# A change to a kernel

A Trainium2 kernel in Tile. Each change is traced through the code before it is run; then its result is given, and at the end why.

## The inputs

From the reference program:

~~~python
kernel_name = 'mk_macaron_d1_jaxref_r4_484ca6'
~~~

The reference program's inputs, by name, type and shape:

~~~text
L0_attn_x: float32 [32, 512, 256]
L0_attn_Wq: float32 [256, 256]
L0_attn_Wk: float32 [256, 256]
L0_attn_Wv: float32 [256, 256]
L0_attn_Wf: float32 [256, 256]
L0_attn_g_norm_w: float32 [64]
L0_attn_Wo: float32 [256, 256]
L0_ffn_m1: float32 [256, 64]
L0_ffn_m2: float32 [64, 16, 64]
L0_ffn_mb: float32 [16, 64]
L0_ffn_w1: float32 [256, 16, 64]
L0_ffn_w2: float32 [64, 16, 256]
L0_ffn_b2: float32 [256]
~~~

## The kernel

This version passes the check below. Parts that the changes do not touch are left out, as marked.

~~~python
from contextlib import ExitStack
import concourse.bass as bass
import concourse.tile as tile
from concourse import mybir
from concourse._compat import with_exitstack
F32 = mybir.dt.float32
F32R = mybir.dt.float32r
BF16 = mybir.dt.bfloat16
I32 = mybir.dt.int32
AF = mybir.ActivationFunctionType
ALU = mybir.AluOpType
AX = mybir.AxisListType
PSUM = bass.MemoryType.PSUM
P = 128
LN_EPS = 1e-5
NORM_EPS = 1e-5
ROUND = 1.5 * 2.0**14
ROUND2 = 1.5 * 2.0**24
BIG = 2.0**120
F_MAX = 2.0**36
E_MAX = 2.0**98
NLV = 7
SF = 0
SE = NLV + 1
NSLOT = NLV + 2
def _tables():
# ... lines 27 to 57 left out
    }
def _late(ap, lv):
    names = "abc"[: len(ap.shape) - 1]
    outer = " ".join(names)
    h = 1 if lv == 0 else 1 << (lv - 1)
    v = ap.rearrange(f"{outer} (n u h) -> {outer} n u h", u=2, h=h)
    idx = tuple([slice(None)] * (len(names) + 1) + [0 if lv == 0 else 1])
    return v[idx]
class _Engine:
    def __init__(self, plan, name, real):
        self.plan, self.name, self.real = plan, name, real
    def __getattr__(self, method):
        def record(*args, **kw):
            self.plan.record(self.name, method, getattr(self.real, method), args, kw)
        return record
class Plan:
    ACROSS = {"tensor": 197.0, "vector": 150.0, "scalar": 170.0, "gpsimd": 130.0, "sync": 2000.0}
    WITHIN = {"tensor": 0.0, "vector": 127.0, "scalar": 143.0, "gpsimd": 130.0, "sync": 2000.0}
    DMA_BYTES = 180.0
    def __init__(self, nc):
        self.ops = []
        self.preds = []
        self.rank = []
        self.touched = {}
        self.users = {}
        self.heads = {}
        self.slots = {}
        self.at = None
        for name in ("tensor", "vector", "scalar", "gpsimd", "sync"):
            setattr(self, name, _Engine(self, name, getattr(nc, name)))
    @staticmethod
    def free_range(ap):
        dims = list(ap.ap)
        row = dims[0][0]
        first = ap.offset % row if row else ap.offset
        return first, first + sum(abs(s) * (n - 1) for s, n in dims[1:])
    @staticmethod
    def width(ap):
        n = 1
        for k in list(ap.shape)[1:]:
            n *= k
        return n
    def cost(self, engine, method, out, ins, kw, accum):
        if engine == "sync":
            sb = [a for a in [out, *ins] if a.space == bass.MemoryType.SB][0]
            size = 2 if sb.dtype == BF16 else 4
            return max(650.0, self.width(sb) * list(sb.shape)[0] * size / self.DMA_BYTES)
        if method in ("memset", "preload_act_table_set"):
            return 200.0
        n = max(self.width(a) for a in [out, *ins] if a is not None)
        in_psum = any(a.space == PSUM for a in [out, *ins])
        ptrs = sum(self.width(a) == 1 for a in ins) + accum
        if engine == "tensor":
            k = self.width(out)
            if method == "transpose":
                return 110.0
            if out.dtype == F32 and ins[0].dtype == F32:
                if list(out.shape)[0] > 64:
                    return max(212.0, k * 4 / 2.4 + 5)
                return k * 4 / 4.8 + 38
            return max(100.0 if ins[0].dtype == F32R else 56.0, k / 2.4 + 2.5)
        if engine == "vector":
            if method in ("tensor_copy", "tensor_scalar", "tensor_scalar_mul") and not in_psum:
                return n / 1.92 + 50 + 50 * ptrs
            return n / 0.96 + 68
        if engine == "scalar":
            return n / 1.2 + (51 if in_psum else 93) + 93 * ptrs
        if method == "tensor_scalar":
            return n * 0.85 + 100
        return n * 2.1 + 90
    def record(self, engine, method, call, args, kw):
# ... lines 129 to 143 left out
        for ap, writes in [(a, False) for a in ins] + [(a, True) for a in outs]:
            if ap.space not in (PSUM, bass.MemoryType.SB):
                continue
            t = ap.tensor.name
            lo, hi = (0, 1 << 30) if ap.space == PSUM else self.free_range(ap)
            if t not in self.touched:
                self.touched[t] = []
                self.users[t] = set()
# ... lines 152 to 175 left out
        for (_, bufs), tiles in self.slots.items():
# ... lines 177 to 231 left out
    def issue(self, tc):
        with tc.manual_schedule():
            for i in self.order():
                _, call, args, kw, _ = self.ops[i]
                call(*args, **kw)
# ... lines 237 to 260 left out
):
    nc = plan = Plan(tc.nc)
    NB, T, DM = x.shape
    H, DK = 4, 64
    NP = H // 2
    NCH = T // P
    KC = DM // P
    D1, D2 = mb.shape
    FF = D1 * D2
    NFC = FF // P
    DL = m1.shape[1]
    TU = 2 * P
    NU = T // TU
    G = 512 // D2
    def bc(ap, axis, n):
        a = ap.unsqueeze(axis)
        shape = list(a.shape)
        shape[axis] = n
        return a.to_broadcast(shape)
    cp = ctx.enter_context(tc.tile_pool(name="const", bufs=1))
    fast = ctx.enter_context(ExitStack())
    def pool(stack, name, bufs=1, psum=False):
        if psum:
            return stack.enter_context(tc.tile_pool(name=name, bufs=bufs, space=PSUM))
        return stack.enter_context(tc.tile_pool(name=name, bufs=bufs))
    fp, sp, kp = (pool(fast, n) for n in ("ffn", "seq", "chunk"))
    ps_m, ps_f, ps_a, ps_s = (
        pool(fast, n, k, True) for n, k in (("ps_m", 2), ("ps_f", 3), ("ps_a", 2), ("ps_s", 1))
    )
    xs = {}
    def load_x(b):
        t = sp.tile([P, NCH, DM], F32, tag="x", name=f"x_{b}", bufs=4)
        nc.sync.dma_start(out=t, in_=x[b].rearrange("(c p) d -> p c d", p=P))
        xs[b] = t
    def split(name, shape, src_load, tag, pool, bufs=1):
        st = pool.tile(shape, F32, tag=tag, name=f"st_{name}", bufs=bufs)
        src_load(st)
        hl = cp.tile([shape[0], 2] + shape[1:], F32R, tag=name, name=f"{name}_hl")
        nc.scalar.copy(hl[:, 0], st)
        nc.vector.tensor_sub(hl[:, 1], st, hl[:, 0])
        return hl
    ident = cp.tile([P, P], F32, tag="ident", name="ident")
    nc.sync.dma_start(out=ident, in_=ident_d)
    load_x(0)
    m1_hl = split(
        "m1", [P, KC, 2, DL],
        lambda st: [
            nc.sync.dma_start(out=st[:, :, u, :], in_=m1.rearrange("(kc p) l -> p kc l", p=P))
            for u in range(2)
        ], "xT", fp, 3,
    )
    m2_st = fp.tile([P, FF], F32, tag="hT", name="m2_st", bufs=2)
    for u in range(2):
        nc.sync.dma_start(out=m2_st[u * DL : (u + 1) * DL], in_=m2.rearrange("l a b -> l (a b)"))
    m2_a = cp.tile([P, FF], F32R, tag="m2a", name="m2_a")
    nc.scalar.copy(m2_a, m2_st)
    m2_b = cp.tile([DL + 2, FF], F32R, tag="m2b", name="m2_b")
    nc.vector.tensor_sub(m2_b[0:DL], m2_st[0:DL], m2_a[0:DL])
    mb_st = fp.tile([DL + 2, FF], F32, tag="hT", name="mb_st", bufs=2)
    mb_hi = fp.tile([DL + 2, FF], F32R, tag="eqT", name="mb_hi", bufs=3)
# ... lines 321 to 324 left out
    rows = slice(DL, DL + 2)
    nc.scalar.copy(mb_hi[rows], mb_st[rows])
    sel = cp.tile([DL + 2, 1], F32, tag="sel", name="sel")
# ... lines 328 to 331 left out
    sgn = cp.tile([DL + 2, 1], F32, tag="sgn", name="sgn")
    nc.vector.tensor_scalar(sgn[rows], sel[rows], 2.0, -1.0, ALU.mult, ALU.add)
    nc.vector.tensor_scalar(m2_b[rows], m2_b[rows], sgn[rows], None, ALU.mult)
    pick_f = kp.tile([P, P], F32, tag="aw", name="pick_f", bufs=5)
    nc.sync.dma_start(out=pick_f, in_=pick_d)
    pick = cp.tile([P, P], BF16, tag="pick", name="pick")
    nc.vector.tensor_copy(pick, pick_f)
    w1_hl = split(
        "w1", [P, KC, FF],
        lambda st: nc.sync.dma_start(out=st, in_=w1.rearrange("(kc p) a b -> p kc (a b)", p=P)),
        "hT", fp, 2,
    )
    w2_v = w2.rearrange("b (c u) m -> u b c m", u=2)
    w2_hl = split(
        "w2", [P, NFC, DM],
        lambda st: [
            nc.sync.dma_start(out=st[u * D2 : (u + 1) * D2], in_=w2_v[u]) for u in range(2)
        ], "hT", fp, 2,
    )
    hb2 = cp.tile([P, DM], F32, tag="hb2", name="hb2")
    nc.sync.dma_start(out=hb2, in_=b2.unsqueeze(0).to_broadcast([P, DM]))
    nc.vector.tensor_scalar_mul(hb2, hb2, 0.5)
    def proj(w):
        return lambda st: nc.sync.dma_start(out=st, in_=w.rearrange("(kc p) e -> p kc e", p=P))
    wq_hl = split("wq", [P, KC, DM], proj(wq), "qT", sp)
    wk_hl = split("wk", [P, KC, DM], proj(wk), "kT", sp)
    def load_vf(st):
        nc.sync.dma_start(out=st[:, :, 0:DM], in_=wv.rearrange("(kc p) e -> p kc e", p=P))
        nc.sync.dma_start(out=st[:, :, DM:], in_=wf.rearrange("(kc p) e -> p kc e", p=P))
    wvf_hl = split("wvf", [P, KC, 2 * DM], load_vf, "v", sp)
    gw = cp.tile([P, 1], F32, tag="gw", name="gw")
    for u in range(2):
        nc.sync.dma_start(out=gw[u * DK : (u + 1) * DK], in_=g_norm_w.unsqueeze(1))
    def load_wo(st):
        nc.sync.dma_start(out=st, in_=wo.rearrange("(kc p) e -> p kc e", p=P))
        nc.vector.tensor_scalar(st, st, gw, None, ALU.mult)
    wo_hl = split("wo", [P, KC, DM], load_wo, "ktok", sp)
    cum_st = sp.tile([P, 4, P], F32, tag="L", name="cum_st")
    nc.sync.dma_start(out=cum_st, in_=cum_d)
    cum = cp.tile([P, 4, P], F32R, tag="cum", name="cum")
    nc.scalar.copy(cum, cum_st)
    causal = cp.tile([P, P], F32, tag="causal", name="causal")
    nc.sync.dma_start(out=causal, in_=causal_d)
    one = cp.tile([P, 1], F32, tag="one", name="one")
    nc.gpsimd.memset(one, 1.0)
    eighth = cp.tile([P, 2], F32, tag="eighth", name="eighth")
# ... lines 378 to 380 left out
    run = cp.tile([P, 8], F32, tag="run", name="run")
    nc.gpsimd.memset(run, 0.0)
    eqs, lr2s = [], []
    for n in range(2):
        t = cp.tile([P, D1, D2], BF16, tag=f"eq{n}", name=f"eq{n}")
        nc.gpsimd.memset(t.rearrange("p g d -> p (g d)"), 1.0)
        eqs.append(t)
        t = cp.tile([DL + 2, TU], F32R, tag=f"lr2{n}", name=f"lr2{n}")
        nc.gpsimd.memset(t.bitcast(F32), 1.0)
        lr2s.append(t)
    st = ps_s.tile([P, 2, NP, 2, DK], F32, tag="st", name="st")
    nc.vector.memset(st.rearrange("p i a u m -> p (i a u m)"), 0.0)
    def inv_sqrt(pool, var, n, scale, eps, name):
        v = pool.tile([P, n], F32, tag="rs_v", name=f"rsv_{name}", bufs=2)
        nc.vector.tensor_scalar(v, var, scale, eps, ALU.mult, ALU.add)
        return newton(pool, v, n, name)
    def newton(pool, v, n, name):
        y = pool.tile([P, n], F32, tag="rs_y", name=f"rsy_{name}", bufs=2)
        a = pool.tile([P, n], F32, tag="rs_a", name=f"rsa_{name}", bufs=2)
        nc.scalar.activation(y, v, AF.Ln)
        nc.scalar.activation(y, y, AF.Exp, scale=-0.5)
        nc.vector.tensor_mul(a, y, y)
        nc.vector.scalar_tensor_tensor(a, a, -0.5, v, ALU.mult, ALU.mult)
        nc.vector.scalar_tensor_tensor(y, a, 1.5, y, ALU.add, ALU.mult)
        return y
    def norm(xt, pool, name):
        st = pool.tile([P, NCH, 6], F32, tag="ln_st", name=f"st_{name}", bufs=2)
        mv = pool.tile([P, NCH, 2], F32, tag="ln_mv", name=f"mv_{name}", bufs=2)
        for c in range(NCH):
            nc.vector.bn_stats(st[:, c, :], xt[:, c, :])
            nc.vector.bn_aggr(mv[:, c, :], st[:, c, :])
        rstd = inv_sqrt(pool, mv[:, :, 1], NCH, 1.0, LN_EPS, name)
        nmr = pool.tile([P, NCH], F32, tag="ln_nmr", name=f"nmr_{name}", bufs=2)
        nc.vector.scalar_tensor_tensor(nmr, mv[:, :, 0], -1.0, rstd, ALU.mult, ALU.mult)
        return nmr, rstd
    def norm_transposed(xt, nmr, rstd, c0, hi, lo, psum, tag, name):
        pt = psum.tile([P, KC, 2, P], F32, tag=tag, name=f"pxT_{name}")
        for n in range(2):
            c = c0 + n
            xn = kp.tile([P, DM], F32, tag="xn", name=f"xn_{name}_{c}", bufs=2)
            nc.scalar.activation(
                xn, xt[:, c, :], AF.Identity, bias=nmr[:, c : c + 1], scale=rstd[:, c : c + 1]
            )
            for kc in range(KC):
                nc.tensor.transpose(pt[:, kc, n, :], xn[:, kc * P : (kc + 1) * P], ident)
        ptv = pt.rearrange("p k n t -> p k (n t)")
        nc.scalar.copy(hi, ptv)
        nc.vector.tensor_sub(lo, ptv, hi)
    def mm3(o, ws, xs_, first=True, last=True, **kw):
        n = len(ws)
        for i in range(n):
            (wh, wl), (xh, xl) = ws[i], xs_[i]
            for j, (a, b_) in enumerate(((wh, xh), (wh, xl), (wl, xh))):
                nc.tensor.matmul(
                    o, a, b_, start=(first and i == 0 and j == 0),
                    stop=(last and i == n - 1 and j == 2), **kw,
                )
    n_eq, n_lr = [0], [0]
    def ffn_a(unit):
        xt, name, u, lnorm = unit["x"], unit["name"], unit["u"], unit["norm"]
# ... lines 441 to 443 left out
        nmr, rstd = lnorm[0]
        c0 = u * 2
        nm = f"{name}_{u}"
        xT = fp.tile([P, 2, KC, TU], F32R, tag="xT", name=f"xT_{nm}", bufs=3)
        unit["xT"] = xT
        norm_transposed(xt, nmr, rstd, c0, xT[:, 0], xT[:, 1], ps_m, "ps", nm)
        nc.gpsimd.tensor_add(xt[:, c0 : c0 + 2, :], xt[:, c0 : c0 + 2, :], bc(hb2, 1, 2))
        yield 440
        pl = ps_m.tile([P, TU], F32, tag="ps", name=f"pl_{nm}")
# ... lines 453 to 457 left out
        lr = fp.tile([P, TU], F32R, tag="lr", name=f"lr_{nm}", bufs=2)
# ... lines 459 to 464 left out
        eqT = fp.tile([P, NFC, TU], BF16, tag="eqT", name=f"eqT_{nm}", bufs=3)
        unit["eqT"] = eqT
        for n in range(2):
            eq = eqs[n_eq[0] % 2]
            n_eq[0] += 1
            for hf in range(FF // 512):
                pm = ps_m.tile([P, G, D2], F32, tag="ps", name=f"pm_{nm}_{n}_{hf}")
# ... lines 472 to 476 left out
                mx = fp.tile([P, G], F32, tag="mx", name=f"mx_{nm}_{n}_{hf}", bufs=2)
# ... lines 478 to 486 left out
    def ffn_w1(unit):
        xT, eqT = unit["xT"], unit["eqT"]
        nm = f"{unit['name']}_{unit['u']}"
        hT = fp.tile([P, 2, NFC, TU], F32R, tag="hT", name=f"hT_{nm}", bufs=2)
        unit["hT"] = hT
        for f2 in range(0, NFC, 2):
            pd = ps_f.tile([P, 2, TU], F32, tag="ps", name=f"pd_{nm}_{f2}")
            for i in range(2):
                fc = f2 + i
                fcols = slice(fc * P, (fc + 1) * P)
                nc.tensor.matmul(pd[:, i, :], pick, eqT[:, fc, :], start=True, stop=False)
                mm3(
                    pd[:, i, :],
                    [(w1_hl[:, 0, kc, fcols], w1_hl[:, 1, kc, fcols]) for kc in range(KC)],
                    [(xT[:, 0, kc], xT[:, 1, kc]) for kc in range(KC)], first=False,
                )
            hi, lo = hT[:, 0, f2 : f2 + 2, :], hT[:, 1, f2 : f2 + 2, :]
            nc.scalar.activation(hi, pd, AF.Relu)
            nc.vector.scalar_tensor_tensor(lo, pd, 0.0, hi, ALU.max, ALU.subtract)
            yield 1530
    def ffn_w2(unit):
        xt, hT, c0 = unit["x"], unit["hT"], unit["u"] * 2
        nm = f"{unit['name']}_{unit['u']}"
        po = ps_f.tile([P, 2, DM], F32, tag="ps", name=f"po_{nm}")
        for n in range(2):
            tok = slice(n * P, (n + 1) * P)
            mm3(
                po[:, n, :], [(hT[:, 0, fc, tok], hT[:, 1, fc, tok]) for fc in range(NFC)],
                [(w2_hl[:, 0, fc], w2_hl[:, 1, fc]) for fc in range(NFC)],
            )
            yield 2620
        nc.vector.scalar_tensor_tensor(
            xt[:, c0 : c0 + 2, :], po, 0.5, xt[:, c0 : c0 + 2, :], ALU.mult, ALU.add
        )
        if unit["last"]:
            b = unit["b"]
            nc.sync.dma_start(
                out=out[b].rearrange("(c p) d -> p c d", p=P)[:, c0 : c0 + 2, :],
                in_=xt[:, c0 : c0 + 2, :],
            )
    def project_out(xt, o, rs, name):
        o_v = o.rearrange("p c (h e) -> p (c h) e", e=DK)
        oT = sp.tile([P, 2, KC, T], F32R, tag="X", name=f"oT_{name}")
        for u in range(NU):
            hs = slice(u * 2 * H, (u + 1) * 2 * H)
            nc.vector.tensor_tensor(o_v[:, hs], o_v[:, hs], bc(rs[:, hs], 2, DK), ALU.mult)
            pt = ps_a.tile([P, KC, 2, P], F32, tag="ps", name=f"poT_{name}_{u}")
            for n in range(2):
                for kc in range(KC):
                    nc.tensor.transpose(
                        pt[:, kc, n, :], o[:, 2 * u + n, kc * P : (kc + 1) * P], ident
                    )
            ptv = pt.rearrange("p k n t -> p k (n t)")
            tok = slice(u * TU, (u + 1) * TU)
            nc.scalar.copy(oT[:, 0, :, tok], ptv)
            nc.vector.tensor_sub(oT[:, 1, :, tok], ptv, oT[:, 0, :, tok])
            yield 440
        for u in range(NU):
            py = ps_a.tile([P, 2, DM], F32, tag="ps", name=f"py_{name}_{u}")
            for n in range(2):
                tok = slice((2 * u + n) * P, (2 * u + n + 1) * P)
                mm3(
                    py[:, n, :], [(oT[:, 0, kc, tok], oT[:, 1, kc, tok]) for kc in range(KC)],
                    [(wo_hl[:, 0, kc], wo_hl[:, 1, kc]) for kc in range(KC)],
                )
            nc.vector.tensor_add(
                xt[:, 2 * u : 2 * u + 2, :], py, xt[:, 2 * u : 2 * u + 2, :]
            )
            yield 1310
    def attention(b):
        xt = xs[b]
        nmr, rstd = norm(xt, sp, f"a{b}")
        yield 0
        X = sp.tile([P, 2, KC, T], F32R, tag="X", name=f"X_{b}")
        for u in range(NU):
            tok = slice(u * TU, (u + 1) * TU)
            norm_transposed(
                xt, nmr, rstd, 2 * u, X[:, 0, :, tok], X[:, 1, :, tok], ps_a, "ps", f"a{b}_{u}"
            )
            yield 440
        kT = sp.tile([P, NP, T], F32, tag="kT", name=f"kT_{b}")
        qT = sp.tile([P, NP, T], F32, tag="qT", name=f"qT_{b}")
        v = sp.tile([P, NCH, DM], F32, tag="v", name=f"v_{b}")
        L = sp.tile([P, NCH, DM], F32, tag="L", name=f"L_{b}")
        sums = sp.tile([P, 8], F32, tag="sums", name=f"sums_{b}", bufs=2)
        n_sum = NCH
        def project(w_hl, is_q, pr):
            cols = slice(pr * P, (pr + 1) * P)
            pp = ps_a.tile([P, T], F32, tag="ps", name=f"pqk_{b}_{pr}_{is_q}")
# ... lines 576 to 579 left out
            sg = sp.tile([P, T], F32, tag="sg", name=f"sg_{b}_{pr}_{is_q}", bufs=1)
# ... lines 581 to 587 left out
            else:
                nc.vector.tensor_mul(kT[:, pr, :], pp, sg)
        for c in range(NCH):
            pvf = ps_a.tile([P, 2 * DM], F32, tag="ps", name=f"pvf_{b}_{c}")
# ... lines 592 to 601 left out
        for pr in range(NP):
            project(wk_hl, False, pr)
            yield 1300
        for pr in range(NP):
# ... lines 606 to 608 left out
        Lhl = sp.tile([P, 2, NCH, DM], F32R, tag="X", name=f"Lhl_{b}")
# ... lines 610 to 617 left out
        ktok = sp.tile([P, NCH, DM], F32, tag="ktok", name=f"ktok_{b}")
        for c2 in range(0, NCH, 2):
            pk = ps_a.tile([P, 2, DM], F32, tag="ps", name=f"pk_{b}_{c2}")
            for c in range(2):
                for pr in range(NP):
                    nc.tensor.transpose(
                        pk[:, c, pr * P : (pr + 1) * P],
                        kT[:, pr, (c2 + c) * P : (c2 + c + 1) * P], ident,
                    )
            nc.scalar.copy(ktok[:, c2 : c2 + 2, :], pk)
            yield 440
        ep = sp.tile([P, NCH, DM], F32, tag="ep", name=f"ep_{b}")
        sd = sp.tile([P, NCH, DM], F32, tag="sd", name=f"sd_{b}")
        inner, outer = slice(1, 3), slice(0, 4, 3)
        for blocks, terms in (
            (inner, ([(1, 1)], [(0, 2)])), (outer, ([(1, 0), (3, 1)], [(0, 3), (2, 2)]))
        ):
            pc = ps_a.tile([P, 2, DM], F32, tag="ps", name=f"pc_{b}_{len(terms[0])}")
# ... lines 636 to 643 left out
            hl = sp.tile([P, 2, 2, DM], F32, tag="t1", name=f"hl_{b}_{len(terms[0])}")
# ... lines 645 to 647 left out
            for d, sign in ((e, -0.125), (g, 0.125)):
                t = sp.tile([P, 2, DM], F32, tag="sg", name=f"el_{b}_{len(terms[0])}_{sign}")
# ... lines 650 to 659 left out
        o = sp.tile([P, NCH, DM], F32, tag="t1", name=f"o_{b}")
        lsum = sp.tile([P, NCH, H], F32, tag="lsum", name=f"lsum_{b}", bufs=2)
        sts = [None]
        for c in range(NCH - 1):
# ... lines 664 to 672 left out
            t = kp.tile([P, 2, NP, P], F32, tag="sts", name=f"sts_{b}_{c}", bufs=2)
# ... lines 674 to 676 left out
        def block(c):
            tok = slice(c * P, (c + 1) * P)
            nm = f"{b}_{c}"
            def by_pairs(po_, a_, m_, q_, i_):
                for pr in range(NP):
                    if c > 0:
                        nc.tensor.matmul(
                            po_[:, pr * P : (pr + 1) * P], q_[:, pr], sts[c][:, i_, pr, :],
                            start=True, stop=False,
                        )
                    for u in range(2):
                        hc = slice((2 * pr + u) * DK, (2 * pr + u + 1) * DK)
                        for i in range(2):
                            nc.tensor.matmul(
                                po_[i * 64 : (i + 1) * 64, hc],
                                a_[u][:, pr, i * 64 : (i + 1) * 64], m_[:, c, hc],
                                start=(c == 0), stop=(c == 0 or u == 1),
                            )
            def token_pairs(k_, q_, name):
                res = []
                for u in range(2):
                    r = slice(u * DK, (u + 1) * DK)
                    pp = ps_a.tile([P, NP, P], F32, tag="ps", name=f"p{name}_{nm}_{u}")
                    for pr in range(NP):
                        nc.tensor.matmul(
                            pp[:, pr, :], k_[r, pr], q_[r, pr], start=True, stop=True
                        )
                    m = kp.tile([P, NP, P], F32, tag="aw", name=f"{name}_{nm}_{u}", bufs=5)
                    nc.vector.tensor_tensor(m, pp, bc(causal, 1, NP), ALU.mult)
                    res.append(m)
                return res
            a = token_pairs(kT[:, :, tok], qT[:, :, tok], "a")
            psd = ps_a.tile([P, NP, P], F32, tag="ps", name=f"psd_{nm}")
            for pr in range(NP):
                nc.tensor.transpose(psd[:, pr, :], sd[:, c, pr * P : (pr + 1) * P], ident)
            sdT = kp.tile([P, NP, P], F32, tag="sdT", name=f"sdT_{nm}", bufs=2)
            nc.scalar.copy(sdT, psd)
            yield 1090
            px = ps_a.tile([P, DM], F32, tag="ps", name=f"px_{nm}")
            by_pairs(px, a, sd, qT[:, :, tok], 0)
            p = kp.tile([P, H, DK], F32, tag="p", name=f"p_{nm}", bufs=2)
            pf = p.rearrange("p h m -> p (h m)")
            nc.vector.tensor_mul(pf, px, ep[:, c, :])
            nmx = kp.tile([P, H], F32, tag="nmx", name=f"nmx_{nm}", bufs=2)
# ... lines 721 to 728 left out
            ppT = ps_a.tile([P, NP, P], F32, tag="ps", name=f"ppT_{nm}")
            for pr in range(NP):
                nc.tensor.transpose(ppT[:, pr, :], pf[:, pr * P : (pr + 1) * P], ident)
            pT = kp.tile([P, NP, P], F32, tag="pT", name=f"pT_{nm}", bufs=2)
            nc.scalar.copy(pT, ppT)
            yield 220
            w = token_pairs(sdT, pT, "w")
            yield 870
            po = ps_a.tile([P, DM], F32, tag="ps", name=f"poa_{nm}")
# ... lines 738 to 753 left out
        sq = sp.tile([P, NCH, DM], F32, tag="ep", name=f"sq_{b}")
        nc.gpsimd.tensor_mul(sq, o, o)
        ss = sp.tile([P, NCH * H], F32, tag="ss", name=f"ss_{b}", bufs=2)
# ... lines 757 to 760 left out
        l2 = sp.tile([P, NCH * H], F32, tag="l2", name=f"l2_{b}", bufs=2)
# ... lines 762 to 766 left out
    def attention_any(xt):
        nmr, rstd = norm(xt, sp, "any")
        X = sp.tile([P, 2, KC, T], F32R, tag="X", name="X")
        for u in range(NU):
            tok = slice(u * TU, (u + 1) * TU)
            norm_transposed(
                xt, nmr, rstd, 2 * u, X[:, 0, :, tok], X[:, 1, :, tok], ps_a, "ps", f"any{u}"
            )
        kT = sp.tile([P, NP, T], F32, tag="kT", name="kT")
        for pr in range(NP):
            cols = slice(pr * P, (pr + 1) * P)
            for w_hl in (wq_hl, wk_hl):
                pp = ps_a.tile([P, 512], F32, tag="ps", name="pqk")
# ... lines 780 to 783 left out
                sg = sp.tile([P, T], F32, tag="sg", name="sg")
# ... lines 785 to 797 left out
        v = sp.tile([P, NCH, DM], F32, tag="v", name="v")
        g8 = sp.tile([P, NCH, DM], F32, tag="g8", name="g8")
        s = sp.tile([P, NCH, DM], F32, tag="s", name="s")
        for c in range(NCH):
            pvf = ps_a.tile([P, 512], F32, tag="ps", name="pvf")
# ... lines 803 to 815 left out
        sT = sp.tile([P, NP, T], F32, tag="sT", name=f"sT", bufs=1)
        k = sp.tile([P, NCH, DM], F32, tag="k", name=f"k", bufs=1)
        for pr in range(NP):
            pt = ps_a.tile([P, 512], F32, tag="ps", name=f"psT_{pr}")
# ... lines 820 to 824 left out
        for c2 in range(0, NCH - 1, 2):
            pk = ps_a.tile([P, 2, DM], F32, tag="ps", name=f"pk_{c2}")
# ... lines 827 to 833 left out
        o = sp.tile([P, NCH, DM], F32, tag="o", name=f"o", bufs=1)
        hk = hv = None
        for c in range(NCH):
# ... lines 837 to 839 left out
            d = kp.tile([P, NSLOT * DM + P], F32, tag="d", name=f"d_{nm}", bufs=1)
            for s0 in range(0, NSLOT, 2):
                pd = ps_a.tile([P, 512], F32, tag="ps", name=f"pdl_{nm}_{s0}")
# ... lines 843 to 862 left out
            dT = kp.tile([P, NP, NLV + 1, P], F32, tag="dT", name=f"dT_{nm}", bufs=1)
            for pr in range(NP):
                for hf in range(2):
                    pd = ps_a.tile([P, 512], F32, tag="ps", name=f"pdT_{nm}_{pr}_{hf}")
# ... lines 867 to 875 left out
            sd = kp.tile([P, NLV + 1, DM], F32, tag="sd", name=f"sd_{nm}", bufs=1)
            nc.gpsimd.tensor_mul(sd, dd[:, 0 : NLV + 1, :], bc(s[:, c, :], 1, NLV + 1))
            sdT = kp.tile([P, NP, NLV, P], F32, tag="sdT", name=f"sdT_{nm}", bufs=1)
            nc.gpsimd.tensor_mul(sdT, dT[:, :, 0:NLV, :], bc(sT[:, :, tok], 2, NLV))
            pa = ps_a.tile([P, H, P], F32, tag="ps", name=f"pa_{nm}")
# ... lines 881 to 885 left out
            for l0 in range(0, NLV + 1, 2):
                a = kp.tile([P, 2, H, P], F32, tag="a", name=f"a_{nm}_{l0}", bufs=2)
# ... lines 888 to 890 left out
                px = ps_a.tile([P, 2, DM], F32, tag="ps", name=f"px_{nm}_{l0}")
# ... lines 892 to 920 left out
            p = kp.tile([P, H, DK], F32, tag="p", name=f"p_{nm}", bufs=2)
            pf = p.rearrange("p h m -> p (h m)")
            nc.gpsimd.tensor_add(pf, dd[:, 1, :], dd[:, 2, :])
            mx = kp.tile([P, H], F32, tag="amx", name=f"amx_{nm}", bufs=2)
# ... lines 925 to 927 left out
            sm = kp.tile([P, H], F32, tag="asm", name=f"asm_{nm}", bufs=2)
# ... lines 929 to 931 left out
            ppT = ps_a.tile([P, NP, P], F32, tag="ps", name=f"ppT_{nm}")
            for pr in range(NP):
                nc.tensor.transpose(ppT[:, pr, :], pf[:, pr * P : (pr + 1) * P], ident)
            pT = kp.tile([P, NP, P], F32, tag="pT", name=f"pT_{nm}", bufs=1)
            nc.scalar.copy(pT, ppT)
            end = kp.tile([P, NP], F32, tag="end", name=f"end_{nm}", bufs=2)
# ... lines 938 to 940 left out
            for l0 in range(0, NLV + 1, 4):
                pw = ps_r.tile([P, H, 4, P // 2], F32, tag="pw", name=f"pw_{nm}_{l0}")
# ... lines 943 to 960 left out
            po = ps_a.tile([P, DM], F32, tag="ps", name=f"poa_{nm}")
# ... lines 962 to 974 left out
            if not last_c:
                pu = ps_a.tile([P, 4, DK], F32, tag="ps", name=f"pu_{nm}")
# ... lines 977 to 985 left out
                hk_n = kp.tile([P, NP, DK], F32, tag="hk", name=f"hk_{nm}", bufs=2)
# ... lines 987 to 1003 left out
        ss = sp.tile([P, NCH * H], F32, tag="ss", name="ss")
        sq = sp.tile([P, NCH, DM], F32, tag="s", name="sq")
# ... lines 1006 to 1009 left out
        for _ in project_out(xt, o, inv_sqrt(sp, ss, NCH * H, 1.0 / DK, NORM_EPS, "o"), "any"):
            pass
    def units(name, b, last):
        lnorm = []
        return [
            {"x": xs[b], "b": b, "name": f"{name}{b}", "u": u, "norm": lnorm, "last": last}
            for u in range(NU)
        ]
    def chain(*gens):
        for g in gens:
            yield from g
    def merge(*streams):
        live = [[0.0, total, g] for total, g in streams if total]
        while live:
            s_ = min(live, key=lambda z: z[0] / z[1])
            r_ = next(s_[2], None)
            if r_ is None:
                live.remove(s_)
            else:
                s_[0] += r_ + 1.0
    A_COST = 440 + 650 + 4 * 432
    B_COST = 4 * 1530 + 2 * 2620
    ATT_COST = 36000
    pend = []
    def ffn_b(unit):
        g1 = ffn_w1(unit)
        g2 = ffn_w2(pend.pop(0)) if pend else iter(())
        for i in range(4):
            yield next(g1)
            if i % 2 == 1:
                r_ = next(g2, None)
                if r_ is not None:
                    yield r_
        for r_ in chain(g1, g2):
            yield r_
        pend.append(unit)
    def flush_b():
        while pend:
            yield from ffn_w2(pend.pop(0))
    def run_a(us):
        for u in us:
            yield from ffn_a(u)
    def run_b(us, flush):
        for u in us:
            yield from ffn_b(u)
        if flush:
            yield from flush_b()
# ... lines 1057 to 1074 left out
    for _ in run_a(fu[0]):
# ... lines 1076 to 1078 left out
    for _ in ffn_stream([(fu[0], fu.get(1))]):
        pass
    for _ in flush_b():
# ... lines 1082 to 1096 left out
    for _ in flush_b():
        pass
    gu = units("g", NB - 1, True)
    for _ in run_a(gu):
        pass
    for _ in run_b(gu, True):
        pass
    over = sp.tile([P, 8], F32, tag="sums", name="over", bufs=2)
    nc.vector.tensor_scalar(over[:, 0:NCH], run[:, 0:NCH], F_MAX, None, ALU.is_gt)
    nc.vector.tensor_scalar(over[:, NCH:], run[:, NCH:], E_MAX, None, ALU.is_gt)
    any_ = cp.tile([P, 1], F32, tag="any", name="any_")
    nc.vector.tensor_reduce(any_, over, AX.X, ALU.add)
    pn = ps_a.tile([1, 1], F32, tag="ps", name="pn")
    nc.tensor.matmul(pn, any_, one, start=True, stop=True)
    again = cp.tile([1, 1], I32, tag="again", name="again")
# ... lines 1112 to 1118 left out
    with tc.If(redo > 0), ExitStack() as slow:
        rp = pool(slow, "redo")
        tri = rp.tile([P, NSLOT, P], F32, tag="tri", name="tri")
        nc.sync.dma_start(out=tri, in_=tri_d)
        am = rp.tile([P, NLV + 1, P], F32, tag="am", name="am")
        nc.sync.dma_start(out=am, in_=am_d)
        ones = rp.tile([P, DK], F32, tag="ones", name="ones")
        nc.gpsimd.memset(ones, 1.0)
        q_bd = rp.tile([P, NP, NCH, 2, P], F32, tag="qbd", name="q_bd")
        nc.gpsimd.memset(q_bd.rearrange("p a c u t -> p (a c u t)"), 0.0)
        p_at, hv_bd = [], []
        for n in range(2):
            t = rp.tile([P, H, P], F32, tag=f"pat{n}", name=f"p_at{n}")
            nc.gpsimd.memset(t.rearrange("p h t -> p (h t)"), 0.0)
            p_at.append(t)
        for n in range(3):
            t = rp.tile([P, NP, P], F32, tag=f"hvbd{n}", name=f"hv_bd{n}")
            nc.gpsimd.memset(t.rearrange("p h t -> p (h t)"), 0.0)
            hv_bd.append(t)
        with tc.For_i(0, NB) as b:
            xt = rp.tile([P, NCH, DM], F32, tag="x", name="x_any")
            def rows_of(ap):
                return ap[bass.ds(b, 1)].rearrange("o (c p) d -> p (o c) d", p=P)
            nc.sync.dma_start(out=xt, in_=rows_of(x))
            def ffn_any(name):
                nonlocal fp, kp, ps_m, ps_f
                lnorm = []
                with ExitStack() as stack:
                    fp, kp = pool(stack, f"{name}_f"), pool(stack, f"{name}_k")
                    ps_m, ps_f = (pool(stack, f"{name}_{i}", 2, True) for i in "mf")
                    for u in range(NU):
                        unit = {"x": xt, "name": name, "u": u, "norm": lnorm, "last": False}
                        for g in (ffn_a(unit), ffn_w1(unit), ffn_w2(unit)):
                            for _ in g:
                                pass
# ... lines 1154 to 1160 left out
_INS = [
# ... lines 1162 to 1164 left out
def kernel(**inputs):
# ... lines 1166 to 1171 left out
    for name, a in named:
# ... lines 1173 to 1175 left out
        args.append(nc.dram_tensor(f"in_{name}_dram", a.shape, dt, kind="ExternalInput").ap())
    shape = arrays["in_L0_attn_x_dram"].shape
    args.append(nc.dram_tensor("out_0_dram", shape, F32, kind="ExternalOutput").ap())
# ... lines 1179 to 1183 left out
~~~

## The check

Each version is built for the chip and then run in the instruction-level simulator with its race detector on. The run must end, and the outputs must be finite and agree with the reference within bounds. A version can fail by a data race, a semaphore race, a deadlock, NaN or inf, wrong values, a read of memory that it has not written, or a refusal by the build. The simulator fills memory that was never written with NaN and refuses most reads of bytes that still belong to an earlier tile. Tile gives a tile its slot at its first write; tiles of one tag take their slots in the order in which the code first writes them, while other ready work may be reordered; a deadlock over slots is found when the kernel is built.

## Change 1, to the kernel above

~~~diff
--- before.py
+++ after.py
@@ -7,6 +7,7 @@
 F32R = mybir.dt.float32r
 BF16 = mybir.dt.bfloat16
 I32 = mybir.dt.int32
+U16 = mybir.dt.uint16
 AF = mybir.ActivationFunctionType
 ALU = mybir.AluOpType
 AX = mybir.AxisListType
@@ -100,7 +101,7 @@
     def cost(self, engine, method, out, ins, kw, accum):
         if engine == "sync":
             sb = [a for a in [out, *ins] if a.space == bass.MemoryType.SB][0]
-            size = 2 if sb.dtype == BF16 else 4
+            size = 2 if sb.dtype in (BF16, U16) else 4
             return max(650.0, self.width(sb) * list(sb.shape)[0] * size / self.DMA_BYTES)
         if method in ("memset", "preload_act_table_set"):
             return 200.0
@@ -142,10 +143,11 @@
             ins = [a for a in ins if a is not accum]
         preds = {}
         for ap, writes in [(a, False) for a in ins] + [(a, True) for a in outs]:
-            if ap.space not in (PSUM, bass.MemoryType.SB):
+            if not hasattr(ap.tensor, "tag_meta"):
                 continue
             t = ap.tensor.name
-            lo, hi = (0, 1 << 30) if ap.space == PSUM else self.free_range(ap)
+            by_range = ap.space == bass.MemoryType.SB
+            lo, hi = self.free_range(ap) if by_range else (0, 1 << 30)
             if t not in self.touched:
                 self.touched[t] = []
                 self.users[t] = set()
@@ -279,11 +281,12 @@
         return a.to_broadcast(shape)
     cp = ctx.enter_context(tc.tile_pool(name="const", bufs=1))
     fast = ctx.enter_context(ExitStack())
-    def pool(stack, name, bufs=1, psum=False):
+    def pool(stack, name, bufs=1, psum=False, space=PSUM):
         if psum:
-            return stack.enter_context(tc.tile_pool(name=name, bufs=bufs, space=PSUM))
+            return stack.enter_context(tc.tile_pool(name=name, bufs=bufs, space=space))
         return stack.enter_context(tc.tile_pool(name=name, bufs=bufs))
     fp, sp, kp = (pool(fast, n) for n in ("ffn", "seq", "chunk"))
+    dp = pool(fast, "dram", 1, True, bass.MemoryType.DRAM)
     ps_m, ps_f, ps_a, ps_s = (
         pool(fast, n, k, True) for n, k in (("ps_m", 2), ("ps_f", 3), ("ps_a", 2), ("ps_s", 1))
     )
@@ -292,31 +295,34 @@
         t = sp.tile([P, NCH, DM], F32, tag="x", name=f"x_{b}", bufs=4)
         nc.sync.dma_start(out=t, in_=x[b].rearrange("(c p) d -> p c d", p=P))
         xs[b] = t
-    def split(name, shape, src_load, tag, pool, bufs=1):
-        st = pool.tile(shape, F32, tag=tag, name=f"st_{name}", bufs=bufs)
-        src_load(st)
+    def split(name, shape, src_load, tag, pool, bufs=1, pieces=1):
         hl = cp.tile([shape[0], 2] + shape[1:], F32R, tag=name, name=f"{name}_hl")
-        nc.scalar.copy(hl[:, 0], st)
-        nc.vector.tensor_sub(hl[:, 1], st, hl[:, 0])
+        n = shape[1] // pieces
+        for i in range(pieces):
+            st = pool.tile([shape[0], n] + shape[2:], F32, tag=tag, name=f"st_{name}{i}", bufs=bufs)
+            part = slice(i * n, (i + 1) * n)
+            src_load(st, part)
+            nc.scalar.copy(hl[:, 0, part], st)
+            nc.vector.tensor_sub(hl[:, 1, part], st, hl[:, 0, part])
         return hl
     ident = cp.tile([P, P], F32, tag="ident", name="ident")
     nc.sync.dma_start(out=ident, in_=ident_d)
     load_x(0)
     m1_hl = split(
         "m1", [P, KC, 2, DL],
-        lambda st: [
+        lambda st, _: [
             nc.sync.dma_start(out=st[:, :, u, :], in_=m1.rearrange("(kc p) l -> p kc l", p=P))
             for u in range(2)
         ], "xT", fp, 3,
     )
-    m2_st = fp.tile([P, FF], F32, tag="hT", name="m2_st", bufs=2)
+    m2_st = fp.tile([P, FF], F32, tag="hT", name="m2_st", bufs=6)
     for u in range(2):
         nc.sync.dma_start(out=m2_st[u * DL : (u + 1) * DL], in_=m2.rearrange("l a b -> l (a b)"))
     m2_a = cp.tile([P, FF], F32R, tag="m2a", name="m2_a")
     nc.scalar.copy(m2_a, m2_st)
     m2_b = cp.tile([DL + 2, FF], F32R, tag="m2b", name="m2_b")
     nc.vector.tensor_sub(m2_b[0:DL], m2_st[0:DL], m2_a[0:DL])
-    mb_st = fp.tile([DL + 2, FF], F32, tag="hT", name="mb_st", bufs=2)
+    mb_st = fp.tile([DL + 2, FF], F32, tag="hT", name="mb_st", bufs=6)
     mb_hi = fp.tile([DL + 2, FF], F32R, tag="eqT", name="mb_hi", bufs=3)
     for r in range(2):
         nc.sync.dma_start(
@@ -338,31 +344,34 @@
     nc.vector.tensor_copy(pick, pick_f)
     w1_hl = split(
         "w1", [P, KC, FF],
-        lambda st: nc.sync.dma_start(out=st, in_=w1.rearrange("(kc p) a b -> p kc (a b)", p=P)),
-        "hT", fp, 2,
+        lambda st, part: nc.sync.dma_start(
+            out=st, in_=w1.rearrange("(kc p) a b -> p kc (a b)", p=P)[:, part]
+        ),
+        "hT", fp, 6, 2,
     )
     w2_v = w2.rearrange("b (c u) m -> u b c m", u=2)
     w2_hl = split(
         "w2", [P, NFC, DM],
-        lambda st: [
-            nc.sync.dma_start(out=st[u * D2 : (u + 1) * D2], in_=w2_v[u]) for u in range(2)
-        ], "hT", fp, 2,
+        lambda st, part: [
+            nc.sync.dma_start(out=st[u * D2 : (u + 1) * D2], in_=w2_v[u][:, part])
+            for u in range(2)
+        ], "hT", fp, 6, 2,
     )
     hb2 = cp.tile([P, DM], F32, tag="hb2", name="hb2")
     nc.sync.dma_start(out=hb2, in_=b2.unsqueeze(0).to_broadcast([P, DM]))
     nc.vector.tensor_scalar_mul(hb2, hb2, 0.5)
     def proj(w):
-        return lambda st: nc.sync.dma_start(out=st, in_=w.rearrange("(kc p) e -> p kc e", p=P))
+        return lambda st, _: nc.sync.dma_start(out=st, in_=w.rearrange("(kc p) e -> p kc e", p=P))
     wq_hl = split("wq", [P, KC, DM], proj(wq), "qT", sp)
     wk_hl = split("wk", [P, KC, DM], proj(wk), "kT", sp)
-    def load_vf(st):
+    def load_vf(st, _):
         nc.sync.dma_start(out=st[:, :, 0:DM], in_=wv.rearrange("(kc p) e -> p kc e", p=P))
         nc.sync.dma_start(out=st[:, :, DM:], in_=wf.rearrange("(kc p) e -> p kc e", p=P))
     wvf_hl = split("wvf", [P, KC, 2 * DM], load_vf, "v", sp)
     gw = cp.tile([P, 1], F32, tag="gw", name="gw")
     for u in range(2):
         nc.sync.dma_start(out=gw[u * DK : (u + 1) * DK], in_=g_norm_w.unsqueeze(1))
-    def load_wo(st):
+    def load_wo(st, _):
         nc.sync.dma_start(out=st, in_=wo.rearrange("(kc p) e -> p kc e", p=P))
         nc.vector.tensor_scalar(st, st, gw, None, ALU.mult)
     wo_hl = split("wo", [P, KC, DM], load_wo, "ktok", sp)
@@ -413,19 +422,28 @@
         nmr = pool.tile([P, NCH], F32, tag="ln_nmr", name=f"nmr_{name}", bufs=2)
         nc.vector.scalar_tensor_tensor(nmr, mv[:, :, 0], -1.0, rstd, ALU.mult, ALU.mult)
         return nmr, rstd
-    def norm_transposed(xt, nmr, rstd, c0, hi, lo, psum, tag, name):
-        pt = psum.tile([P, KC, 2, P], F32, tag=tag, name=f"pxT_{name}")
+    def halves(ap):
+        names = "abc"[: len(ap.shape) - 1]
+        outer = " ".join(names)
+        return ap.bitcast(U16).rearrange(f"{outer} (d h) -> {outer} h d", h=2)
+    def transposed(out, planes, rows, name):
+        n, cols = rows
+        d = dp.tile([n, 2, cols], U16, tag=f"t{n}", name=f"d_{name}", bufs=3)
+        nc.sync.dma_start(out=d.rearrange("(n p) h e -> p n h e", p=P), in_=planes)
+        nc.sync.dma_start_transpose(out=out.bitcast(U16), in_=d.rearrange("n h e -> (n h) e"))
+    def norm_transposed(xt, nmr, rstd, c0, hi, lo, name):
+        planes = kp.tile([P, 2, 2, DM], U16, tag="xpl", name=f"xpl_{name}", bufs=2)
         for n in range(2):
             c = c0 + n
             xn = kp.tile([P, DM], F32, tag="xn", name=f"xn_{name}_{c}", bufs=2)
             nc.scalar.activation(
                 xn, xt[:, c, :], AF.Identity, bias=nmr[:, c : c + 1], scale=rstd[:, c : c + 1]
             )
-            for kc in range(KC):
-                nc.tensor.transpose(pt[:, kc, n, :], xn[:, kc * P : (kc + 1) * P], ident)
-        ptv = pt.rearrange("p k n t -> p k (n t)")
-        nc.scalar.copy(hi, ptv)
-        nc.vector.tensor_sub(lo, ptv, hi)
+            nc.scalar.copy(planes[:, n], halves(xn))
+        xf = kp.tile([P, KC, 2 * P], F32, tag="xTf", name=f"xTf_{name}", bufs=2)
+        transposed(xf, planes, (2 * P, DM), name)
+        nc.scalar.copy(hi, xf)
+        nc.gpsimd.tensor_sub(lo, xf, hi)
     def mm3(o, ws, xs_, first=True, last=True, **kw):
         n = len(ws)
         for i in range(n):
@@ -446,9 +464,9 @@
         nm = f"{name}_{u}"
         xT = fp.tile([P, 2, KC, TU], F32R, tag="xT", name=f"xT_{nm}", bufs=3)
         unit["xT"] = xT
-        norm_transposed(xt, nmr, rstd, c0, xT[:, 0], xT[:, 1], ps_m, "ps", nm)
+        norm_transposed(xt, nmr, rstd, c0, xT[:, 0], xT[:, 1], nm)
         nc.gpsimd.tensor_add(xt[:, c0 : c0 + 2, :], xt[:, c0 : c0 + 2, :], bc(hb2, 1, 2))
-        yield 440
+        yield 0
         pl = ps_m.tile([P, TU], F32, tag="ps", name=f"pl_{nm}")
         mm3(
             pl, [(m1_hl[:, 0, kc].rearrange("p u l -> p (u l)"),
@@ -487,8 +505,7 @@
     def ffn_w1(unit):
         xT, eqT = unit["xT"], unit["eqT"]
         nm = f"{unit['name']}_{unit['u']}"
-        hT = fp.tile([P, 2, NFC, TU], F32R, tag="hT", name=f"hT_{nm}", bufs=2)
-        unit["hT"] = hT
+        unit["hT"] = []
         for f2 in range(0, NFC, 2):
             pd = ps_f.tile([P, 2, TU], F32, tag="ps", name=f"pd_{nm}_{f2}")
             for i in range(2):
@@ -500,7 +517,9 @@
                     [(w1_hl[:, 0, kc, fcols], w1_hl[:, 1, kc, fcols]) for kc in range(KC)],
                     [(xT[:, 0, kc], xT[:, 1, kc]) for kc in range(KC)], first=False,
                 )
-            hi, lo = hT[:, 0, f2 : f2 + 2, :], hT[:, 1, f2 : f2 + 2, :]
+            hT = fp.tile([P, 2, 2, TU], F32R, tag="hT", name=f"hT_{nm}_{f2}", bufs=6)
+            unit["hT"].append(hT)
+            hi, lo = hT[:, 0], hT[:, 1]
             nc.scalar.activation(hi, pd, AF.Relu)
             nc.vector.scalar_tensor_tensor(lo, pd, 0.0, hi, ALU.max, ALU.subtract)
             yield 1530
@@ -508,13 +527,16 @@
         xt, hT, c0 = unit["x"], unit["hT"], unit["u"] * 2
         nm = f"{unit['name']}_{unit['u']}"
         po = ps_f.tile([P, 2, DM], F32, tag="ps", name=f"po_{nm}")
-        for n in range(2):
-            tok = slice(n * P, (n + 1) * P)
-            mm3(
-                po[:, n, :], [(hT[:, 0, fc, tok], hT[:, 1, fc, tok]) for fc in range(NFC)],
-                [(w2_hl[:, 0, fc], w2_hl[:, 1, fc]) for fc in range(NFC)],
-            )
-            yield 2620
+        for f2 in range(0, NFC, 2):
+            h = hT[f2 // 2]
+            for n in range(2):
+                tok = slice(n * P, (n + 1) * P)
+                mm3(
+                    po[:, n, :], [(h[:, 0, i, tok], h[:, 1, i, tok]) for i in range(2)],
+                    [(w2_hl[:, 0, f2 + i], w2_hl[:, 1, f2 + i]) for i in range(2)],
+                    first=(f2 == 0 and n == 0), last=(f2 == NFC - 2), skip_group_check=True,
+                )
+            yield 1310
         nc.vector.scalar_tensor_tensor(
             xt[:, c0 : c0 + 2, :], po, 0.5, xt[:, c0 : c0 + 2, :], ALU.mult, ALU.add
         )
@@ -526,21 +548,19 @@
             )
     def project_out(xt, o, rs, name):
         o_v = o.rearrange("p c (h e) -> p (c h) e", e=DK)
+        opl = sp.tile([P, NCH, 2, DM], U16, tag="ep", name=f"opl_{name}")
+        of = sp.tile([P, KC, T], F32, tag="ktok", name=f"oTf_{name}")
         oT = sp.tile([P, 2, KC, T], F32R, tag="X", name=f"oT_{name}")
         for u in range(NU):
             hs = slice(u * 2 * H, (u + 1) * 2 * H)
+            blocks = slice(2 * u, 2 * u + 2)
             nc.vector.tensor_tensor(o_v[:, hs], o_v[:, hs], bc(rs[:, hs], 2, DK), ALU.mult)
-            pt = ps_a.tile([P, KC, 2, P], F32, tag="ps", name=f"poT_{name}_{u}")
-            for n in range(2):
-                for kc in range(KC):
-                    nc.tensor.transpose(
-                        pt[:, kc, n, :], o[:, 2 * u + n, kc * P : (kc + 1) * P], ident
-                    )
-            ptv = pt.rearrange("p k n t -> p k (n t)")
+            nc.scalar.copy(opl[:, blocks], halves(o[:, blocks, :]))
             tok = slice(u * TU, (u + 1) * TU)
-            nc.scalar.copy(oT[:, 0, :, tok], ptv)
-            nc.vector.tensor_sub(oT[:, 1, :, tok], ptv, oT[:, 0, :, tok])
-            yield 440
+            transposed(of[:, :, tok], opl[:, blocks], (TU, DM), f"o{name}_{u}")
+            nc.scalar.copy(oT[:, 0, :, tok], of[:, :, tok])
+            nc.gpsimd.tensor_sub(oT[:, 1, :, tok], of[:, :, tok], oT[:, 0, :, tok])
+            yield 0
         for u in range(NU):
             py = ps_a.tile([P, 2, DM], F32, tag="ps", name=f"py_{name}_{u}")
             for n in range(2):
@@ -561,11 +581,12 @@
         for u in range(NU):
             tok = slice(u * TU, (u + 1) * TU)
             norm_transposed(
-                xt, nmr, rstd, 2 * u, X[:, 0, :, tok], X[:, 1, :, tok], ps_a, "ps", f"a{b}_{u}"
+                xt, nmr, rstd, 2 * u, X[:, 0, :, tok], X[:, 1, :, tok], f"a{b}_{u}"
             )
             yield 440
         kT = sp.tile([P, NP, T], F32, tag="kT", name=f"kT_{b}")
         qT = sp.tile([P, NP, T], F32, tag="qT", name=f"qT_{b}")
+        kpl = sp.tile([P, NP, 2, T], U16, tag="ep", name=f"kpl_{b}")
         v = sp.tile([P, NCH, DM], F32, tag="v", name=f"v_{b}")
         L = sp.tile([P, NCH, DM], F32, tag="L", name=f"L_{b}")
         sums = sp.tile([P, 8], F32, tag="sums", name=f"sums_{b}", bufs=2)
@@ -587,6 +608,7 @@
                 )
             else:
                 nc.vector.tensor_mul(kT[:, pr, :], pp, sg)
+                nc.scalar.copy(kpl[:, pr], halves(kT[:, pr, :]))
         for c in range(NCH):
             pvf = ps_a.tile([P, 2 * DM], F32, tag="ps", name=f"pvf_{b}_{c}")
             tok = slice(c * P, (c + 1) * P)
@@ -616,16 +638,7 @@
         s = L
         yield 0
         ktok = sp.tile([P, NCH, DM], F32, tag="ktok", name=f"ktok_{b}")
-        for c2 in range(0, NCH, 2):
-            pk = ps_a.tile([P, 2, DM], F32, tag="ps", name=f"pk_{b}_{c2}")
-            for c in range(2):
-                for pr in range(NP):
-                    nc.tensor.transpose(
-                        pk[:, c, pr * P : (pr + 1) * P],
-                        kT[:, pr, (c2 + c) * P : (c2 + c + 1) * P], ident,
-                    )
-            nc.scalar.copy(ktok[:, c2 : c2 + 2, :], pk)
-            yield 440
+        transposed(ktok, kpl, (DM, T), f"k{b}")
         ep = sp.tile([P, NCH, DM], F32, tag="ep", name=f"ep_{b}")
         sd = sp.tile([P, NCH, DM], F32, tag="sd", name=f"sd_{b}")
         inner, outer = slice(1, 3), slice(0, 4, 3)
@@ -657,6 +670,11 @@
             nc.vector.tensor_mul(g, g, s[:, blocks])
             yield 440 if blocks is inner else 900
         nc.vector.tensor_max(run, run, sums)
+        dpl = sp.tile([P, NCH, 2, DM], U16, tag="t1", name=f"dpl_{b}")
+        for c2 in range(0, NCH, 2):
+            nc.scalar.copy(dpl[:, c2 : c2 + 2], halves(sd[:, c2 : c2 + 2, :]))
+        sdT = sp.tile([P, 2, KC, T], F32R, tag="X", name=f"sdT_{b}").bitcast(F32)[:, 0]
+        transposed(sdT, dpl, (T, DM), f"s{b}")
         o = sp.tile([P, NCH, DM], F32, tag="t1", name=f"o_{b}")
         lsum = sp.tile([P, NCH, H], F32, tag="lsum", name=f"lsum_{b}", bufs=2)
         sts = [None]
@@ -706,12 +724,7 @@
                     res.append(m)
                 return res
             a = token_pairs(kT[:, :, tok], qT[:, :, tok], "a")
-            psd = ps_a.tile([P, NP, P], F32, tag="ps", name=f"psd_{nm}")
-            for pr in range(NP):
-                nc.tensor.transpose(psd[:, pr, :], sd[:, c, pr * P : (pr + 1) * P], ident)
-            sdT = kp.tile([P, NP, P], F32, tag="sdT", name=f"sdT_{nm}", bufs=2)
-            nc.scalar.copy(sdT, psd)
-            yield 1090
+            yield 870
             px = ps_a.tile([P, DM], F32, tag="ps", name=f"px_{nm}")
             by_pairs(px, a, sd, qT[:, :, tok], 0)
             p = kp.tile([P, H, DK], F32, tag="p", name=f"p_{nm}", bufs=2)
@@ -732,7 +745,7 @@
             pT = kp.tile([P, NP, P], F32, tag="pT", name=f"pT_{nm}", bufs=2)
             nc.scalar.copy(pT, ppT)
             yield 220
-            w = token_pairs(sdT, pT, "w")
+            w = token_pairs(sdT[:, :, tok], pT, "w")
             yield 870
             po = ps_a.tile([P, DM], F32, tag="ps", name=f"poa_{nm}")
             by_pairs(po, w, v, pT, 1)
@@ -770,7 +783,7 @@
         for u in range(NU):
             tok = slice(u * TU, (u + 1) * TU)
             norm_transposed(
-                xt, nmr, rstd, 2 * u, X[:, 0, :, tok], X[:, 1, :, tok], ps_a, "ps", f"any{u}"
+                xt, nmr, rstd, 2 * u, X[:, 0, :, tok], X[:, 1, :, tok], f"any{u}"
             )
         kT = sp.tile([P, NP, T], F32, tag="kT", name="kT")
         for pr in range(NP):
@@ -1027,8 +1040,8 @@
                 live.remove(s_)
             else:
                 s_[0] += r_ + 1.0
-    A_COST = 440 + 650 + 4 * 432
-    B_COST = 4 * 1530 + 2 * 2620
+    A_COST = 650 + 4 * 432
+    B_COST = 4 * 1530 + 4 * 1310
     ATT_COST = 36000
     pend = []
     def ffn_b(unit):
@@ -1036,10 +1049,9 @@
         g2 = ffn_w2(pend.pop(0)) if pend else iter(())
         for i in range(4):
             yield next(g1)
-            if i % 2 == 1:
-                r_ = next(g2, None)
-                if r_ is not None:
-                    yield r_
+            r_ = next(g2, None)
+            if r_ is not None:
+                yield r_
         for r_ in chain(g1, g2):
             yield r_
         pend.append(unit)
@@ -1118,6 +1130,7 @@
     )
     with tc.If(redo > 0), ExitStack() as slow:
         rp = pool(slow, "redo")
+        dp = pool(slow, "redo_d", 1, True, bass.MemoryType.DRAM)
         tri = rp.tile([P, NSLOT, P], F32, tag="tri", name="tri")
         nc.sync.dma_start(out=tri, in_=tri_d)
         am = rp.tile([P, NLV + 1, P], F32, tag="am", name="am")
~~~

### Trace

1. The diff, in order.
   - `U16` is added, and `cost` counts 2 bytes for it.
   - `record` now tracks every tensor that has `tag_meta`. SBUF is tracked by `free_range`; PSUM and DRAM are tracked whole.
   - `pool` takes a space, and `dp` is a DRAM pool.
   - `split` gains `pieces`. Tag `hT` goes from 2 large slots to 6 small ones.
   - `halves`, `transposed` and `norm_transposed` replace PE transposes by plane copies, a DRAM bounce and a DMA transpose (tags `xpl`, `xTf`, `t256`, `t512`).
   - `ffn_w1` and `ffn_w2` work in four pieces, and `po` becomes one accumulation group over two halves.
   - `project_out` gets `opl` (tag `ep`) and `of` (tag `ktok`).
   - `attention` gets `kpl` (`ep`), `dpl` (`t1`) and `sdT` (`X`), and loses `pk` and `psd`.
   - The costs change, `ffn_b` interleaves every step, and the slow path gets its own `dp`.

2. Pieces of `split`. `B_COST` has 4 steps of `f2`, so NFC=8 and FF=1024; DM=256 gives KC=2. `m2_st` and `mb_st` are 4096 B each. Six tiles fill six slots. `hl[:, 0, part]` covers 0 and 1 for w1, then 0:4 and 4:8 for w2, which is all of it.

3. Can the six `hT` slots deadlock? Each piece is `[128,2,2,256]` F32, 4096 B. In `ffn_b` the old unit holds 4 pieces. Trip 0 writes one new piece (5 live), and then `next(g2)` consumes old piece 0. Trip 1 again reaches 5, and so does trip 3. The peak is 5 of 6. In the slow path `ffn_w1` writes 4, then `ffn_w2` reads 4. No cycle.

4. Does `po` lose sums? It is `[128,2,256]` F32, exactly one 2 KiB bank. `first=(f2 == 0 and n == 0)` sets the start flag on the first matmul only. The Trainium skill says that this clears the written-bits of the whole bank on the quadrants touched, and that a later matmul overwrites where the bit is clear. So n=1 at f2=0 overwrites columns 256 to 511, and f2=2, 4, 6 accumulate in both halves. `po` is tracked as one whole tile. Sound.

5. Layout of `transposed`. For `norm_transposed`, `planes` is `[p, n, h, e]` and DRAM holds `[256,2,256]`. Its view `(n h) e` is `[512,256]`. The output `[128,2,256]` F32 seen as U16 is `[128,2,512]`, where column 2t+h is half h of token t and row e is kc*128+p. That restores the F32 words. For `ktok`: source `[256,2,512]`, output `[128,4,512]` U16, e=c*128+p. For `sdT`: source `[512,2,256]`, output `[128,2,1024]`. All three agree. ScalarE computes in fp32, and integers to 65535 pass exactly.
   The Trainium skill wants HWDGE, a 2-byte dtype, an SBUF destination and partitions in multiples of 16. The `sync` issuer, U16 and 128 partitions meet these. All transposes use one queue, so no second transposing stream exists. DRAM bounces are Tile's tiles, so the read waits for the write.

6. Slots of reused tags. `ep`: `kpl`, `ep`, `sq`, `opl`, each 4096 B and each read before the next is written. `X`: `X`, `Lhl`, `sdT`, `oT`; the `pc` matmuls that take `Lhl` are in left-out lines, and the blocks reading `sdT` precede `oT`. `t1`: `hl`, `dpl`, `o`, in order. No cycle on the printed lines.

7. SBUF space. Fast path: `hT` falls from 32768 to 24576, `xpl` and `xTf` add 8192, and the old `sdT` frees 2048. It shrinks by 2048 B.
   Slow attention, in bytes: const 74240, `redo` 28416, seq 47872 (with `ep` and `ktok`), chunk 55808, other small tiles 192. Total about 206,500 against about 212,800 usable. It fits by about 6 KB, if the fast pools are closed in the left-out lines.

8. Does the plan see the new bitcast reads? The kernel is emitted with `for i in self.order():`, so order rests on the edges that `record` builds from `free_range`:
   `first = ap.offset % row if row else ap.offset`
   `return first, first + sum(abs(s) * (n - 1) for s, n in dims[1:])`.
   The result is in elements of the AP's own dtype, with no byte scaling. The Trainium skill states that an access pattern's offsets and steps count elements. Earlier bitcasts in printed code (`t.bitcast(F32)` on F32R) keep 4 bytes, so units agreed until now.

9. Test on whole-tile reads. `halves(xn)`: writer 0..255, reader 0..511, overlap. `xf`: writer U16 0..1023, reader F32 0..511, overlap. `of` u=1: writer U16 512..2047, reader F32 256..1023, overlap. `ktok` and `sdT`: writer 0..2047, readers inside it. These edges exist.

10. Test on partial reads through `halves`.
    - `nc.vector.tensor_mul(kT[:, pr, :], pp, sg)` then `nc.scalar.copy(kpl[:, pr], halves(kT[:, pr, :]))`. pr=0: write 0..511, read 0..1023, overlap. pr=1: write 512..1023, read 1024..2047, disjoint.
    - `halves(sd[:, c2 : c2 + 2, :])`. c2=0 reads 0..1023. c2=2 reads 1024..2047, while every F32 write of `sd` ends at or below 1023. Disjoint.
    - `halves(o[:, blocks, :])`. u=1: write 512..1023, read 1024..2047. Disjoint.
    So three read-after-write edges are missing by range. If a bitcast AP carried another tensor name, even more edges would be lost.

11. What follows? Tile orders accesses in the order emitted. A copy emitted before its producer reads what lies there, and no wait is owed. The kT copy for pr=1 then has only the `kpl` slot as a printed constraint, while its producer sits behind a projection and its sigmoid chain (`yield 1300`). In batch 0 the `kT` slot held `st_wk`, so the early read meets bytes never written under `kT_0`, or the old tile's. The `o` copy moved early would give un-normalised finite values instead. The `sd` copy moved early would likewise take unfinished values.
    The body of `order` and parts of `record` are left out. Whether they keep program order within an engine is not printed. The modelled costs and `preds` suggest that ready work may move ahead.

12. Remaining places. `dp` is rebound in the same function scope, so the closures see the slow pool. `yield` values alter merging only. The removed `psd` and `pk` leave no reader: `token_pairs(sdT[:, :, tok], pT, "w")` takes the new `sdT` as F32.

13. Weighing. Layout, slots, space and accumulation close. The fault is the unit mismatch in `free_range` for the second half of `kT`, `sd` and `o`. It is certain as a missing edge and possible, depending on `order`, as a failure. `kT` is met first, so the expected failure is a read of bytes not yet written for that tile. A pass remains possible if the unseen order never lifts those copies.

Verdict before the run: it reads memory that it has not written, or goes out of bounds (chance of passing: 42 in 100).

### Result

The version read memory that it had not written, or went out of bounds.

~~~text
RuntimeError: Attempt to read data for sbuf tensor kT_0_240 (id: 127) accessed memory that's uninitialized
~~~

## Trying a fix

Steps 8, 10 and 11 found this: `kT_0_240` is batch 0's `kT`, likely read through `halves` for `pr` 1 ahead of its `tensor_mul`. A repair must put both ranges in one unit; `free_range` does so for `kT`, `sd` and `o` together.

~~~diff
--- before.py
+++ after.py
@@ -91,6 +91,8 @@
         dims = list(ap.ap)
         row = dims[0][0]
+        size = 2 if ap.dtype in (BF16, U16) else 4
         first = ap.offset % row if row else ap.offset
-        return first, first + sum(abs(s) * (n - 1) for s, n in dims[1:])
+        last = first + sum(abs(s) * (n - 1) for s, n in dims[1:])
+        return first * size, (last + 1) * size - 1
     @staticmethod
     def width(ap):
~~~

For `pr` 1 the write and the U16 read both become bytes 2048 to 4095, so the edge exists; the second halves of `sd` and `o` gain theirs too. The end stays inclusive. The remaining risks are the unprinted comparison in `record` and a slot cycle among `ep`, `t1`, `X` and `ktok`, which the first fault may have hidden. The edges are only made correct, so a pass is likely. Chance of passing: 80 in 100.

The patched version passed the check.

The run confirms that byte ranges are enough for the check, and it passes with the whole change kept; the patched version was not run on a chip. The patch cures the fault. On the printed accesses of mixed width it adds no order beyond true overlaps, though a range still spans the gaps of a strided slice, as before. It gives up the early issue of those copies, and the printed code shows no other place to mend. The try's "must" is too strict: one range for the whole of each such tile would also have made the missing edges, at the price of more order. No run tested the `sd` and `o` edges alone, and that the `pr` 1 copy was the reader stays likely.

## Why change 1 failed

The deciding rule is in the kernel's code: `free_range` returns counts in the access pattern's own elements, and `record` links accesses to one tile by these ranges. The Trainium skill's page on SBUF agrees that offsets and steps count elements. Before the change the printed bitcasts kept 4-byte elements, so the units agreed. A chip would be harmed too (not run): with no wait owed, the copy would take stale bytes into `ktok`.

The trace in hindsight. Right cause. Step 10 decided it; its ranges hold for `kT`, `sd` and `o`.

A false phrase, in step 11: "or the old tile's". The staging tile for wk is `[P, KC, DM]` F32, 2048 bytes, while the `pr` 1 half is bytes 2048..4095, so in batch 0 the old tile does not cover it; only the uninitialised case was open.

Step 11's doubt about the left-out `order` is settled as far as the runs can show: a read of `kT_0` came before its write, and with ranges in bytes that is gone. Steps 6 and 7 rest partly on left-out lines; the patched version, which differs only in `free_range`, builds and passes, which settles their slot and space doubts.

To carry over. When a change bitcasts a tile to another element width under a hand-written dependency tracker, check that ranges are compared in one unit, such as bytes, or that the tile is tracked whole, and test a slice that does not start at offset 0, since slices at 0 still overlap and hide the missing edge.
